# A change to a kernel

A Trainium2 kernel in raw Bass. Each change is traced through the code before it is run; then its result is given, and at the end why.

## The inputs

The reference program's inputs, by name, type and shape:

~~~text
x: float32 [32, 256, 64]
adj: float32 [256, 256]
L0_gnn_weight: float32 [320, 64]
L0_gnn_bias: float32 [64]
L1_gnn_Wh: float32 [8, 64, 128]
L1_gnn_bh: float32 [8, 128]
L1_gnn_W_out: float32 [1024, 64]
L1_gnn_b_out: float32 [64]
~~~

## The kernel

This version passes the check below. Parts that the changes do not touch are left out, as marked.

~~~python
import concourse.bass as bass
from concourse import mybir
from contextlib import ExitStack
P = 128
NEG_INF = 1e16
SLOPE = 0.01
# ... lines 7 to 15 stand in the diff
    B, N, K = x.shape
    HEADS, _, D = wh.shape
    T = N // P
    NM = l0_w.shape[0] // K
    CB = 8
    CHUNKS = B // CB
    PAIRS = CB // 2
    BK = CB * K
    ctx = ExitStack()
    with ctx:
        def sb(name, shape, dt=F32):
            return ctx.enter_context(nc.sbuf_tensor(name, shape, dt))
        def sem(name):
            return ctx.enter_context(nc.semaphore(name))
        bank = [ctx.enter_context(nc.psum_tensor(f"bank{i}", [P, 512], F32)) for i in range(8)]
        ident = sb("ident", [P, P])
        adj_raw = sb("adj_raw", [P, T, N])
        neg_adj = sb("neg_adj", [P, T, N])
        adj_t = sb("adj_t", [P, T, N])
        l0_raw = sb("l0_raw", [P, NM, K])
# ... lines 36 to 43 stand in the diff
        xs = sb("xs", [P, B, T, K])
        xb = sb("xb", [P, 2, CB, T, K])
        hn = sb("hn", [P, 2, T, CB, K])
        sq = sb("sq", [P, T, CB, K])
        ln_sum = sb("ln_sum", [P, CB * T])
        ln_mean = sb("ln_mean", [P, CB * T])
        ln_var = sb("ln_var", [P, CB * T])
# ... lines 51 to 61 stand in the diff
        nmax = sb("nmax", [P, 2, T])
# ... lines 63 to 70 stand in the diff
        m_u = sb("m_u", [P, T, N])
        m_msk = sb("m_msk", [P, T, N])
        m_nv = sb("m_nv", [P, T, N])
        m_nmax = sb("m_nmax", [P, T])
        m_dd = sb("m_dd", [P, T, N])
        m_pt = sb("m_pt", [P, T, N])
# ... lines 77 to 83 stand in the diff
        s_ident0 = sem("ident_zeroed")
        s_const = sem("constants_ready")
        s_w_mix = sem("conv_weights_steps")
        s_negadj = sem("neg_adj_ready")
        s_adj_tp = sem("adj_transposed")
        s_adj_t = sem("adj_t_in_sbuf")
        s_ln = sem("layernorm_step_vector")
        s_ln_m = sem("layernorm_mean")
        s_ln_sq = sem("layernorm_squares")
        s_ln_std = sem("layernorm_std")
        s_hn = sem("layernorm_ready")
        s_xb = sem("residual_with_bias")
        s_pt = sem("pairs_transposed")
        s_pt_sb = sem("pairs_in_sbuf")
# ... lines 98 to 109 stand in the diff
        h_nv = sem("head_masked_max_done")
        h_dd = sem("head_shifted_scores")
        h_st = sem("head_shifted_transposed")
# ... lines 113 to 122 stand in the diff
        m_hv_s = sem("mix_values_in_sbuf")
        m_sc = sem("mix_scores_done")
        m_us = sem("mix_scores_weighted")
        m_mk = sem("mix_mask_done")
        m_nvs = sem("mix_masked_max_done")
        m_dds = sem("mix_shifted_scores")
        m_st = sem("mix_shifted_transposed")
        m_pts = sem("mix_exp_done")
        m_av = sem("mix_applied")
        m_rss = sem("mix_reciprocal")
        m_os_first = sem("mix_output_read_out")
        m_os = sem("mix_output_steps")
        m_y = sem("mix_output_ready")
        s_out = sem("outputs_stored")
        s_apart = sem("apart")
        def slot(b, p, lag):
            q = p - lag
            g = b
            if q < 0:
                q += len(SLOTS)
                g = b - 1
            if SLOTS[q] == MIX:
                g = g - 1
            if type(g) is int and not 0 <= g < B:
                return None
            return SLOTS[q], g
        def heads(h, g):
            return g * HEADS + (h + 1)
        def mixes(g):
            return g + 2
        def rounds(eng, engine, body, mix_sems):
            for s in mix_sems:
                eng.sem_inc(s, 1)
            body(0)
            with nc.Fori(1, B, engines=[engine]) as b:
                body(b)
            body(B)
        def apart(eng):
            eng.sem_inc(s_apart, 1)
        block = ctx.enter_context(nc.Block())
        @block.sync
        def _(sp):
            xv = x.rearrange("b (p t) k -> p b (t k)", t=T)
            xd = xs[:, :, :, :].rearrange("p b t k -> p b (t k)")
            sp.dma_start(adj_raw[:, :, :], adj.rearrange("(p t) m -> p t m", t=T)).then_inc(s_ld_adj, 16)
            for c in range(CHUNKS):
                sp.dma_start(xd[:, c * CB:(c + 1) * CB, :], xv[:, c * CB:(c + 1) * CB, :]).then_inc(s_ld_x[c], 16)
            ov = out.rearrange("b (p t) k -> p b (t k)", t=T)
            def store(g):
                sp.wait_ge(m_y, g + 1)
                sp.dma_start(ov[:, bass.ds(g, 1), :], xd[:, bass.ds(g, 1), :]).then_inc(s_out, 16)
            with nc.Fori(0, B, engines=[mybir.EngineType.SP]) as g:
                store(g)
            sp.wait_ge(s_out, 16 * B)
        @block.gpsimd
        def _(pool):
            lw = l0_w.rearrange("(m k) o -> k m o", k=K)
# ... lines 180 to 198 stand in the diff
                    pool.wait_ge(s_x1, T * (c - 1))
                pool.tensor_tensor(xb[:, c % 2, :, :, :].rearrange("p b t k -> p (b t) k"),
# ... lines 201 to 209 stand in the diff
                    if h == MIX:
                        pool.wait_ge(m_nvs, mixes(g))
                        apart(pool)
                        for t in range(T):
                            last = pool.tensor_scalar(m_dd[:, t, :], m_nv[:, t, :], -1.0, m_nmax[:, t:t + 1],
                                                      ALU.mult, ALU.add)
                        last.then_inc(m_dds, 1)
                        continue
                    pool.wait_ge(h_nv, heads(h, g))
                    if not (type(g) is int and heads(h, g) <= 2):
                        pool.wait_ge(h_st, heads(h, g) - 2)
                    apart(pool)
                    for t in range(T):
# ... lines 223 to 229 stand in the diff
                act.wait_ge(s_ln, 4 * n + 2)
                act.activation(sq[:, :, :, :], hn[:, n % 2, :, :, :], ACT.Square).then_inc(s_ln_sq, 1)
                act.wait_ge(s_ln, 4 * n + 3)
                act.activation(ln_std[:, :], ln_var[:, :], ACT.Sqrt, scale=1.0 / K, bias=eps[:, :]).then_inc(s_ln_std, 1)
            def adj_copy():
                act.wait_ge(s_adj_tp, 1)
                act.activation(adj_t[:, :, :].rearrange("p t n -> p (t n)"), bank[0][:, :], ACT.Copy).then_inc(s_adj_t, 1)
            def conv_act(c):
                for i in range(2):
                    act.wait_ge(s_pt, 2 * c + i + 1)
                    if c >= 1 and i == 0:
                        act.wait_ge(s_cm, 3 * T * c)
                    act.activation(pair_t[:, 2 * i:2 * i + 2, :].rearrange("p a n -> p (a n)"), bank[i][:, :],
                                   ACT.Copy).then_inc(s_pt_sb, 1)
                for t in range(T):
                    act.wait_ge(s_cm, 3 * T * c + t + 1)
                    act.activation(conv_c[:, t, :], bank[2 + t][:, :], ACT.Copy).then_inc(s_cm_sb, 1)
                for t in range(T):
                    act.wait_ge(s_cm, 3 * T * c + T + t + 1)
                    act.activation(conv_d[:, t, :], bank[4 + t][:, :], ACT.Copy).then_inc(s_cm_sb, 1)
            act.wait_ge(s_const, 5)
            adj_copy()
            ln_act(0)
            ln_act(1)
            for c in range(CHUNKS):
# ... lines 255 to 280 stand in the diff
                            act.wait_ge(m_st, mixes(g))
                            act.activation(m_pt[:, :, :].rearrange("p t n -> p (t n)"), ST[:, :], ACT.Exp).then_inc(m_pts, 1)
                        else:
                            act.wait_ge(h_st, heads(h, g))
                            if not (type(g) is int and heads(h, g) <= 2):
                                act.wait_ge(h_av, heads(h, g) - 2)
                            act.activation(pt[:, h % 2, :, :].rearrange("p t n -> p (t n)"), ST[:, :], ACT.Exp)\
                               .then_inc(h_pt, 1)
                    if av is not None and av[0] != MIX:
# ... lines 290 to 310 stand in the diff
            for r in range(2):
                q = slice(r * K, (r + 1) * K)
                dve.tensor_tensor(conv_w[q, 0, q], l0_raw[q, 0, :], l0_sum[q, :], ALU.subtract)
                dve.tensor_tensor(conv_w[q, 1, q], l0_raw[q, 1, :], l0_raw[q, 3, :], ALU.add)
                dve.tensor_scalar(conv_w[q, 2, q], l0_sum[q, :], 2.0, None, ALU.mult).then_inc(s_w_mix, 1)
            dve.wait_ge(s_ld_adj, 16)
            for t in range(T):
                last = dve.tensor_scalar(neg_adj[:, t, :].rearrange("p (s q) -> p s q", s=T),
                                         adj_raw[:, t, :].rearrange("p (q s) -> p s q", s=T), -1.0, None, ALU.mult)
            last.then_inc(s_negadj, 1)
            def layernorm(n, c):
                src = xs[:, c * CB:(c + 1) * CB, :, :].rearrange("p b t k -> p t b k")
                dst = hn[:, n % 2, :, :, :].rearrange("p t b k -> p (t b) k")
                sqv = sq[:, :, :, :].rearrange("p t b k -> p (t b) k")
                def wide(a):
                    return a[:, :].unsqueeze(2).broadcast_to([P, CB * T, K])
                dve.tensor_reduce(ln_sum[:, :].rearrange("p (t b) -> p t b", t=T), src, AX.X, ALU.add).then_inc(s_ln, 1)
                dve.wait_ge(s_ln, 4 * n + 1)
                dve.tensor_scalar(ln_mean[:, :], ln_sum[:, :], 1.0 / K, None, ALU.mult).then_inc(s_ln_m, 1)
                dve.wait_ge(s_ln_m, n + 1)
                dve.tensor_tensor(hn[:, n % 2, :, :, :], src,
                                  wide(ln_mean).rearrange("p (t b) k -> p t b k", t=T), ALU.subtract).then_inc(s_ln, 1)
                dve.wait_ge(s_ln_sq, n + 1)
                dve.tensor_reduce(ln_var[:, :], sqv, AX.X, ALU.add).then_inc(s_ln, 1)
# ... lines 335 to 341 stand in the diff
                    dve.wait_ge(s_pt, 2 * (c - 1))
                layernorm(c, c)
            first_norm(0)
            first_norm(1)
            for c in range(CHUNKS):
                for t in range(T):
                    dve.wait_ge(s_cm, 3 * T * c + 2 * T + t + 1)
                    dve.wait_ge(s_xb, c + 1)
                    dve.tensor_tensor(xs[:, c * CB:(c + 1) * CB, t, :],
                                      bank[6 + t][:, :].rearrange("p (b k) -> p b k", b=CB),
# ... lines 352 to 362 stand in the diff
                dve.tensor_scalar(msk_, u_, 0.0, NEG_INF, ALU.is_equal, ALU.mult).then_inc(s_m, 1)
                dve.wait_ge(s_m, count)
                apart(dve)
                for t in range(T):
                    q = slice(t * N, (t + 1) * N)
                    last = dve.tensor_tensor_reduce(nv_[:, q], msk_[:, q], u_[:, q], 1.0, 3e38, ALU.add, ALU.min,
                                                    nmax_[:, t:t + 1])
# ... lines 370 to 419 stand in the diff
                            weigh(SC[:, :], *flat, m_nmax, m_us, m_mk, m_nvs, mixes(g))
                        else:
                            dve.wait_ge(h_sc, heads(h, g))
                            if not (type(g) is int and heads(h, g) <= 2):
# ... lines 424 to 429 stand in the diff
            pe.wait_ge(s_const, 5)
            pe.wait_ge(s_ld_adj, 16)
            for s in range(T):
                for t in range(T):
                    last = pe.transpose(bank[0][:, s * N + t * P:s * N + (t + 1) * P],
                                        adj_raw[:, t, s:N:T], ident[:, :])
            last.then_inc(s_adj_tp, 1)
            def conv(c):
                pe.wait_ge(s_hn, c + 1)
                for i in range(2):
# ... lines 440 to 443 left out
                    for a in range(2):
                        for t in range(T):
                            g = 2 * (2 * i + a)
                            last = pe.transpose(bank[i][:, a * N + t * P:a * N + (t + 1) * P],
                                                hn[:, c % 2, t, g:g + 2, :].rearrange("p b k -> p (b k)"), ident[:, :])
                    last.then_inc(s_pt, 1)
                for step, (source, w) in enumerate([(None, 2), (conv_c, 1), (conv_d, 0)]):
                    for t in range(T):
                        out_bank = bank[2 + 2 * step + t]
                        if step < 2 and c >= 1:
                            pe.wait_ge(s_cm_sb, 2 * T * (c - 1) + T * step + t + 1)
                        if step == 2 and c >= 1:
                            pe.wait_ge(s_x1, T * (c - 1) + t + 1)
                        if source is not None:
                            pe.wait_ge(s_cm_sb, 2 * T * c + T * step)
                            for m in range(T):
                                pe.matmul(out_bank[:, :], adj_t[:, m, t * P:(t + 1) * P], source[:, m, :],
                                          start=(m == 0), stop=False, skip_group_check=True)
                        for a in range(PAIRS):
                            if step == 0:
                                pe.wait_ge(s_pt_sb, 2 * c + a // 2 + 1)
                            if step == 0 and c == 0:
                                pe.wait_ge(s_w_mix, 3)
                            last = pe.matmul(out_bank[:, a * P:(a + 1) * P], pair_t[:, a, t * P:(t + 1) * P],
                                             conv_w[:, w, :], start=(source is None and a == 0),
                                             stop=(a == PAIRS - 1), skip_group_check=True)
# ... lines 470 to 487 stand in the diff
                    user = slot(b, p, back)
                    if user is not None and user[0] == MIX:
                        pe.wait_ge(s_mix, mixes(user[1]))
                    elif user is not None:
                        pe.wait_ge(s_head, heads(*user))
# ... lines 493 to 507 stand in the diff
                        pe.wait_ge(m_dds if mix else h_dd, mixes(g) if mix else heads(h, g))
                        free(b, p, LAG_ST, h_pt, m_pts)
                        src = m_dd if mix else dd[:, h % 2, :, :]
                        for s in range(T):
                            for t in range(T):
                                last = pe.transpose(ST[:, s * N + t * P:s * N + (t + 1) * P],
                                                    src[:, t, s * P:(s + 1) * P], ident[:, :])
                        last.then_inc(m_st if mix else h_st, 1)
# ... lines 516 to 559 stand in the diff
                                  start=(h == 0), stop=(h == HEADS - 1), skip_group_check=True).then_inc(h_wo, 1)
            rounds(pe, mybir.EngineType.PE, attend, [m_tr, m_sc, m_st, m_av])
_INS = ["x", "adj", "L0_gnn_weight", "L0_gnn_bias", "L1_gnn_Wh", "L1_gnn_bh", "L1_gnn_W_out", "L1_gnn_b_out"]
_OUTS = [((32, 256, 64), "float32")]
def kernel(**inputs):
    import numpy as _np
    import concourse.bacc as _bacc
    from concourse import mybir as _mybir
    from concourse.bass_utils import run_bass_kernel_spmd as _run
    nc = _bacc.Bacc("TRN2", target_bir_lowering=False, num_devices=1)
# ... lines 570 to 574 left out
    for i, (shape, dtype) in enumerate(_OUTS):
# ... lines 576 to 581 left out
~~~

## The check

Each version is built for the chip and then run in the instruction-level simulator with its race detector on. The run must end, and the outputs must be finite and agree with the reference within bounds. A version can fail by a data race, a semaphore race, a deadlock, NaN or inf, wrong values, a read of memory that it has not written, or a refusal by the build. The simulator fills memory that was never written with NaN and refuses most reads of bytes that still belong to an earlier tile. The race detector takes semaphore waits and drains, with what follows from them, as order. Queue order serves between TensorE's matmuls and transposes, except in the row-tile case below; on another engine it does not order a compute instruction's write after an earlier compute instruction's read, whatever the distance. It also counts as data races, when nothing orders them, two engines on one PSUM bank and 32-partition quadrant, reads included; two matmuls from different row tiles of one tiling mode into one bank and quadrant; and two Pool instructions in which different Q7 cores both read or both write the same 16 partitions, the cores being counted from each operand's start partition. A wait on an engine's compute instruction covers its earlier compute instructions. Most reads of SBUF or PSUM bytes last written under another tensor's name are refused, padding included.

## Change 1, to the kernel above

~~~diff
--- before.py
+++ after.py
@@ -7,9 +7,10 @@
 EPS = 1e-5
 MIX = "mix"
 SLOTS = [0, 1, 2, 3, 4, MIX, 5, 6, 7]
-LAG_ST, LAG_AV, LAG_CT, LAG_WO = 2, 3, 4, 5
+LAG_ST, LAG_AV, LAG_ZT, LAG_WO = 2, 3, 4, 5
 def graph_block(nc, x, adj, l0_w, l0_b, wh, bh, w_out, b_out, out):
     F32 = mybir.dt.float32
+    F32R = mybir.dt.float32r
     ALU = mybir.AluOpType
     ACT = mybir.ActivationFunctionType
     AX = mybir.AxisListType
@@ -36,8 +37,13 @@
         l0_sum = sb("l0_sum", [P, K])
         conv_w = sb("conv_w", [P, 3, P])
         l0_bias = sb("l0_bias", [P, K])
-        head_w = sb("head_w", [K, HEADS, D])
-        head_b = sb("head_b", [P, HEADS, D])
+        head_w = sb("head_w", [P, HEADS, D])
+        head_wt = sb("head_wt", [D, HEADS, 2, K])
+        head_b_rows = sb("head_b_rows", [HEADS, D])
+        head_b = sb("head_b", [D, HEADS])
+        head_hi = sb("head_hi", [P, HEADS, D], F32R)
+        head_lo = sb("head_lo", [P, HEADS, D], F32R)
+        gram = sb("gram", [P, HEADS, P], F32R)
         out_w = sb("out_w", [P, HEADS, K])
         out_b = sb("out_b", [P, K])
         eps = sb("eps", [P, 1])
@@ -51,11 +57,15 @@
         ln_std = sb("ln_std", [P, CB * T])
         ln_rs = sb("ln_rs", [P, CB * T])
         pair_t = sb("pair_t", [P, PAIRS, N])
-        conv_c = sb("conv_c", [P, T, BK])
-        conv_d = sb("conv_d", [P, T, BK])
-        x_t = sb("x_t", [K, B, N])
-        ht = sb("ht", [D, 2, N])
-        hv = sb("hv", [P, 4, T, D + 1])
+        conv_cd = sb("conv_cd", [P, 2, T, BK])
+        conv_c, conv_d = conv_cd[:, 0, :, :], conv_cd[:, 1, :, :]
+        z_two = [conv_cd[:, :, :, :].rearrange("p a t (b k) -> p (a t b k)", k=K),
+                 xb[:, :, :, :, :].rearrange("p a b t k -> p (a b t k)")]
+        z_two = [a.rearrange("p (t b r k) -> p t b r k", t=T, b=CB, r=2) for a in z_two]
+        z = sb("z", [P, B, T, K + 1])
+        zt_hi = sb("zt_hi", [P, B, N], F32R)
+        zt_lo = sb("zt_lo", [P, B, N], F32R)
+        y = sb("y", [P, 2, N], F32R)
         u = sb("u", [P, 2, T, N])
         msk = sb("msk", [P, 2, T, N])
         nv = sb("nv", [P, 2, T, N])
@@ -63,8 +73,10 @@
         dd = sb("dd", [P, 2, T, N])
         pt = sb("pt", [P, 2, T, N])
         rs = sb("rs", [P, 2, T])
-        cat = sb("cat", [P, 2, T, D])
-        catl = sb("catl", [P, 2, T, D])
+        pz = sb("pz", [P, 2, T, K])
+        pz_parts = sb("pz_parts", [P, 2, T, 2, K], F32R)
+        pzt = sb("pzt", [P, 2, N], F32R)
+        cat_raw = sb("cat_raw", [D, 2, N])
         cat_t = sb("cat_t", [D, 2, N])
         m_ht = sb("m_ht", [K, N])
         m_hv = sb("m_hv", [P, T, K + 1])
@@ -77,7 +89,7 @@
         m_rs = sb("m_rs", [P, T])
         m_o = sb("m_o", [P, T, K])
         m_l = sb("m_l", [P, T, K])
-        HT, HV, SC, ST, AV, CT, WO = bank[0], bank[1], bank[2], bank[3], bank[4], bank[5], bank[6]
+        Y, HV, SC, ST, AV, CT, WO, ZT = bank
         s_ld_x = [sem(f"x_loaded{c}") for c in range(CHUNKS)]
         s_ld_adj = sem("adj_loaded")
         s_ld_w = sem("weights_loaded")
@@ -98,12 +110,20 @@
         s_cm = sem("conv_matmuls")
         s_cm_sb = sem("conv_in_sbuf")
         s_x1 = sem("x1_ready")
+        s_two = sem("layernorm_doubled")
         s_xt = sem("graphs_transposed")
-        s_xt_sb = sem("graphs_t_in_sbuf")
-        h_ht = sem("head_proj_done")
-        h_ht_sb = sem("head_ht_in_sbuf")
-        h_tr = sem("head_values_transposed")
-        h_hv = sem("head_values_in_sbuf")
+        s_xt_hi = sem("graphs_t_high")
+        s_xt_lo = sem("graphs_t_low")
+        s_wt = sem("head_weights_transposed")
+        s_wt_sb = sem("head_weights_t_in_sbuf")
+        s_w_hi = sem("head_weights_high")
+        s_w_lo = sem("head_weights_low")
+        s_gram = sem("gram_done")
+        s_gram_hi = sem("gram_high")
+        s_gram_lo = sem("gram_low")
+        h_y = sem("head_y_done")
+        h_y_hi = sem("head_y_high")
+        h_y_lo = sem("head_y_low")
         h_sc = sem("head_scores_done")
         h_u = sem("head_scores_weighted")
         h_msk = sem("head_mask_done")
@@ -113,10 +133,14 @@
         h_pt = sem("head_exp_done")
         h_av = sem("head_applied")
         h_rs = sem("head_reciprocal")
-        h_cat = sem("head_normalised")
+        h_pz = sem("head_normalised")
+        h_pz_hi = sem("head_normalised_high")
+        h_pz_lo = sem("head_normalised_low")
+        h_zt = sem("head_normalised_transposed")
+        h_zt_sb = sem("head_normalised_t_in_sbuf")
+        h_ct = sem("head_projected")
+        h_cat = sem("head_projected_with_bias")
         h_lk = sem("head_leaky")
-        h_ct = sem("head_cat_transposed")
-        h_ct_sb = sem("head_cat_t_in_sbuf")
         h_wo = sem("head_projected_out")
         m_ht_sb = sem("mix_ht_in_sbuf")
         m_tr = sem("mix_values_transposed")
@@ -180,19 +204,20 @@
             for r in range(2):
                 pool.dma_start(l0_raw[r * K:(r + 1) * K, :, :], lw).then_inc(s_ld_w, 16)
             pool.dma_start(l0_bias[:, :], l0_b.partition_broadcast(P)).then_inc(s_ld_w, 16)
-            pool.dma_start(head_w[:, :, :], wh.rearrange("h k d -> k h d")).then_inc(s_ld_w, 16)
-            pool.dma_start(head_b[:, :, :], bh.partition_broadcast(P)).then_inc(s_ld_w, 16)
+            for r in range(2):
+                pool.dma_start(head_w[r * K:(r + 1) * K, :, :], wh.rearrange("h k d -> k h d")).then_inc(s_ld_w, 16)
+            pool.dma_start(head_b_rows[:, :], bh).then_inc(s_ld_w, 16)
             pool.dma_start(out_w[:, :, :], w_out.rearrange("(h d) o -> d h o", d=D)).then_inc(s_ld_w, 16)
             pool.dma_start(out_b[:, :], b_out.partition_broadcast(P)).then_inc(s_ld_w, 16)
             pool.memset(ident[:, :], 0.0).then_inc(s_ident0, 1)
             pool.memset(conv_w[:, :, :], 0.0).then_inc(s_const, 1)
             pool.memset(eps[:, :], EPS).then_inc(s_const, 1)
-            pool.memset(hv[:, :, :, D:D + 1], 1.0).then_inc(s_const, 1)
+            pool.memset(z[:, :, :, K:K + 1], 1.0).then_inc(s_const, 1)
             pool.memset(m_hv[:, :, K:K + 1], 1.0).then_inc(s_const, 1)
             pool.wait_ge(s_ident0, 1)
             pool.affine_select(out=ident[:, :], in_=ident[:, :], compare_op=ALU.not_equal, fill=1.0,
                                base=0, pattern=[[-1, P]], channel_multiplier=1).then_inc(s_const, 1)
-            pool.wait_ge(s_ld_w, 7 * 16)
+            pool.wait_ge(s_ld_w, 8 * 16)
             for c in range(CHUNKS):
                 pool.wait_ge(s_ld_x[c], 16)
                 if c >= 2:
@@ -201,9 +226,15 @@
                                    xs[:, c * CB:(c + 1) * CB, :, :].rearrange("p b t k -> p (b t) k"),
                                    l0_bias[:, :].unsqueeze(1).broadcast_to([P, CB * T, K]),
                                    ALU.add).then_inc(s_xb, 1)
-            def shift(b):
+            def attend(b):
                 for p in range(len(SLOTS)):
-                    now = slot(b, p, 0)
+                    now, av = (slot(b, p, k) for k in (0, LAG_AV))
+                    if av is not None and av[0] != MIX:
+                        h, g = av
+                        pool.wait_ge(h_pz_hi, heads(h, g))
+                        apart(pool)
+                        pool.tensor_tensor(pz_parts[:, h % 2, :, 1, :], pz[:, h % 2, :, :],
+                                           pz_parts[:, h % 2, :, 0, :].bitcast(F32), ALU.subtract).then_inc(h_pz_lo, 1)
                     if now is None:
                         continue
                     h, g = now
@@ -223,7 +254,7 @@
                         last = pool.tensor_scalar(dd[:, h % 2, t, :], nv[:, h % 2, t, :], -1.0,
                                                   nmax[:, h % 2, t:t + 1], ALU.mult, ALU.add)
                     last.then_inc(h_dd, 1)
-            rounds(pool, mybir.EngineType.Pool, shift, [m_dds])
+            rounds(pool, mybir.EngineType.Pool, attend, [m_dds])
         @block.scalar
         def _(act):
             def ln_act(n):
@@ -255,26 +286,52 @@
                 conv_act(c)
                 if c + 2 < CHUNKS:
                     ln_act(c + 2)
+            act.activation(head_hi[:, :, :], head_w[:, :, :], ACT.Copy).then_inc(s_w_hi, 1)
+            act.wait_ge(s_wt, 1)
+            for r in range(2):
+                act.activation(head_wt[:, :, r, :], bank[0][:, :].rearrange("d (h k) -> d h k", h=HEADS),
+                               ACT.Copy).then_inc(s_wt_sb, 1)
+            act.activation(head_b[:, :], bank[1][:, 0:HEADS], ACT.Copy).then_inc(s_wt_sb, 1)
+            for i in range(2):
+                act.wait_ge(s_gram, i + 1)
+                act.activation(gram[:, 4 * i:4 * i + 4, :].rearrange("p h k -> p (h k)"), bank[2 + i][:, :],
+                               ACT.Copy).then_inc(s_gram_hi, 1)
+            def doubled(c):
+                act.wait_ge(s_hn, CHUNKS + T * (c + 1))
+                if c >= 2:
+                    act.wait_ge(s_xt, PAIRS * (c - 1))
+                zc = z[:, c * CB:(c + 1) * CB, :, 0:K].rearrange("p b t k -> p t b k")
+                for r in range(2):
+                    act.activation(z_two[c % 2][:, :, :, r, :], zc, ACT.Copy).then_inc(s_two, 1)
             ln_act(CHUNKS)
             ln_act(CHUNKS + 1)
+            doubled(0)
+            doubled(1)
             for i in range(B // 2):
                 act.wait_ge(s_xt, i + 1)
-                act.activation(x_t[:, 2 * i:2 * i + 2, :].rearrange("k b n -> k (b n)"), bank[i % 2][0:K, :],
-                               ACT.Copy).then_inc(s_xt_sb, 1)
+                act.activation(zt_hi[:, 2 * i:2 * i + 2, :].rearrange("k b n -> k (b n)"), bank[i % 2][:, :],
+                               ACT.Copy).then_inc(s_xt_hi, 1)
                 if i % PAIRS == PAIRS - 1 and i // PAIRS + 2 < CHUNKS:
                     ln_act(CHUNKS + i // PAIRS + 2)
+                    doubled(i // PAIRS + 2)
             def attend(b):
                 for p in range(len(SLOTS)):
-                    now, st, av, ct = (slot(b, p, k) for k in (0, LAG_ST, LAG_AV, LAG_CT))
+                    now, st, av, zt = (slot(b, p, k) for k in (0, LAG_ST, LAG_AV, LAG_ZT))
                     if now is not None and now[0] == MIX:
                         act.wait_ge(h_wo, heads(HEADS - 1, now[1]))
                         act.activation(m_ht[:, :], WO[0:K, 0:N], ACT.Copy).then_inc(m_ht_sb, 1)
                     elif now is not None:
                         h, g = now
-                        act.wait_ge(h_ht, heads(h, g))
+                        act.wait_ge(h_y, heads(h, g))
                         if not (type(g) is int and heads(h, g) <= 2):
                             act.wait_ge(h_sc, heads(h, g) - 2)
-                        act.activation(ht[:, h % 2, :], HT[:, 0:N], ACT.Copy).then_inc(h_ht_sb, 1)
+                        act.activation(y[:, h % 2, :], Y[:, 0:N], ACT.Copy).then_inc(h_y_hi, 1)
+                    if zt is not None and zt[0] != MIX:
+                        h, g = zt
+                        act.wait_ge(h_zt, heads(h, g))
+                        if not (type(g) is int and heads(h, g) <= 2):
+                            act.wait_ge(h_ct, heads(h, g) - 2)
+                        act.activation(pzt[:, h % 2, :], ZT[:, 0:N], ACT.Copy).then_inc(h_zt_sb, 1)
                     if st is not None:
                         h, g = st
                         if h == MIX:
@@ -290,21 +347,26 @@
                         h, g = av
                         act.wait_ge(h_rs, heads(h, g))
                         if not (type(g) is int and heads(h, g) <= 2):
-                            act.wait_ge(h_lk, heads(h, g) - 2)
-                        for t in range(T):
-                            last = act.activation(cat[:, h % 2, t, :], AV[:, t * (D + 1):t * (D + 1) + D], ACT.Copy,
+                            act.wait_ge(h_pz_lo, heads(h, g) - 2)
+                        for t in range(T):
+                            last = act.activation(pz[:, h % 2, t, :], AV[:, t * (K + 1):t * (K + 1) + K], ACT.Copy,
                                                   scale=rs[:, h % 2, t:t + 1])
-                        last.then_inc(h_cat, 1)
-                    if ct is not None and ct[0] != MIX:
-                        h, g = ct
+                        last.then_inc(h_pz, 1)
+                        if not (type(g) is int and heads(h, g) <= 2):
+                            act.wait_ge(h_zt, heads(h, g) - 2)
+                        act.wait_ge(h_pz, heads(h, g))
+                        act.activation(pz_parts[:, h % 2, :, 0, :], pz[:, h % 2, :, :], ACT.Copy).then_inc(h_pz_hi, 1)
+                    if zt is not None and zt[0] != MIX:
+                        h, g = zt
                         act.wait_ge(h_ct, heads(h, g))
                         if not (type(g) is int and heads(h, g) <= 2):
-                            act.wait_ge(h_wo, heads(h, g) - 2)
-                        act.activation(cat_t[:, h % 2, :], CT[:, 0:N], ACT.Copy).then_inc(h_ct_sb, 1)
+                            act.wait_ge(h_lk, heads(h, g) - 2)
+                        act.activation(cat_raw[:, h % 2, :], CT[:, 0:N], ACT.Identity, bias=head_b[:, h:h + 1])\
+                           .then_inc(h_cat, 1)
             rounds(act, mybir.EngineType.Activation, attend, [m_ht_sb, m_pts])
         @block.vector
         def _(dve):
-            dve.wait_ge(s_ld_w, 7 * 16)
+            dve.wait_ge(s_ld_w, 8 * 16)
             dve.wait_ge(s_const, 5)
             dve.tensor_tensor(l0_sum[:, :], l0_raw[:, 2, :], l0_raw[:, 4, :], ALU.add).then_inc(s_w_mix, 1)
             dve.wait_ge(s_w_mix, 1)
@@ -335,7 +397,13 @@
                 dve.wait_ge(s_ln_std, n + 1)
                 dve.reciprocal(ln_rs[:, :], ln_std[:, :]).then_inc(s_ln, 1)
                 dve.wait_ge(s_ln, 4 * n + 4)
-                dve.scalar_tensor_tensor(dst, dst, 0.0, wide(ln_rs), ALU.max, ALU.mult).then_inc(s_hn, 1)
+                if n < CHUNKS:
+                    dve.scalar_tensor_tensor(dst, dst, 0.0, wide(ln_rs), ALU.max, ALU.mult).then_inc(s_hn, 1)
+                    return
+                for t in range(T):
+                    dve.scalar_tensor_tensor(z[:, c * CB:(c + 1) * CB, t, 0:K], hn[:, n % 2, t, :, :], 0.0,
+                                             ln_rs[:, t * CB:(t + 1) * CB].unsqueeze(2).broadcast_to([P, CB, K]),
+                                             ALU.max, ALU.mult).then_inc(s_hn, 1)
             def first_norm(c):
                 dve.wait_ge(s_ld_x[c], 16)
                 if c >= 2:
@@ -352,11 +420,24 @@
                                       xb[:, c % 2, :, t, :], ALU.add).then_inc(s_x1, 1)
                 if c + 2 < CHUNKS:
                     first_norm(c + 2)
+            dve.wait_ge(s_w_hi, 1)
+            dve.tensor_tensor(head_lo[:, :, :], head_w[:, :, :], head_hi[:, :, :].bitcast(F32), ALU.subtract).then_inc(s_w_lo, 1)
+            for i in range(2):
+                dve.wait_ge(s_gram_hi, i + 1)
+                part = gram[K:P, 4 * i:4 * i + 4, :].rearrange("p h k -> p (h k)")
+                dve.tensor_tensor(part, bank[2 + i][K:P, :], part.bitcast(F32), ALU.subtract).then_inc(s_gram_lo, 1)
+            def low_parts(c):
+                for i in range(c * PAIRS, (c + 1) * PAIRS):
+                    dve.wait_ge(s_xt_hi, i + 1)
+                    dve.tensor_tensor(zt_lo[:, 2 * i:2 * i + 2, :].rearrange("k b n -> k (b n)"), bank[i % 2][:, :],
+                                      zt_hi[:, 2 * i:2 * i + 2, :].bitcast(F32).rearrange("k b n -> k (b n)"),
+                                      ALU.subtract).then_inc(s_xt_lo, 1)
             for c in range(CHUNKS):
                 dve.wait_ge(s_x1, T * (c + 1))
-                if c >= 2:
-                    dve.wait_ge(s_xt, PAIRS * (c - 1))
                 layernorm(CHUNKS + c, c)
+                if c >= 1:
+                    low_parts(c - 1)
+            low_parts(CHUNKS - 1)
             def weigh(scores, u_, msk_, nv_, nmax_, s_u, s_m, s_n, count):
                 dve.tensor_tensor(u_, scores, neg_adj[:, :, :].rearrange("p t n -> p (t n)"), ALU.mult).then_inc(s_u, 1)
                 dve.wait_ge(s_u, count)
@@ -370,50 +451,39 @@
                 last.then_inc(s_n, 1)
             def attend(b):
                 for p in range(len(SLOTS)):
-                    now, av = (slot(b, p, k) for k in (0, LAG_AV))
-                    if av is not None:
+                    now, av, zt = (slot(b, p, k) for k in (0, LAG_AV, LAG_ZT))
+                    if now is not None and now[0] != MIX:
+                        h, g = now
+                        dve.wait_ge(h_y_hi, heads(h, g))
+                        low = y[K:P, h % 2, :]
+                        dve.tensor_tensor(low, Y[K:P, 0:N], low.bitcast(F32), ALU.subtract).then_inc(h_y_lo, 1)
+                    if av is not None and av[0] != MIX:
                         h, g = av
-                        if h == MIX:
-                            dve.wait_ge(m_av, mixes(g))
-                            dve.reciprocal(m_rs[:, :], AV[:, K:T * (K + 1):K + 1]).then_inc(m_rss, 1)
-                            dve.wait_ge(m_rss, mixes(g))
-                            for t in range(T):
-                                last = dve.scalar_tensor_tensor(m_o[:, t, :], AV[:, t * (K + 1):t * (K + 1) + K],
-                                                                m_rs[:, t:t + 1], out_b[:, :], ALU.mult, ALU.add)
-                            last.then_inc(m_os_first, 1)
-                            dve.wait_ge(m_os_first, mixes(g))
-                            dve.scalar_tensor_tensor(m_l[:, :, :], m_o[:, :, :], SLOPE, m_o[:, :, :],
-                                                     ALU.mult, ALU.max).then_inc(m_os, 1)
-                            dve.wait_ge(m_os, mixes(g))
-                            here = xs[:, bass.ds(g, 1), :, :].rearrange("p b t k -> p (b t) k")
-                            dve.tensor_tensor(here, m_l[:, :, :], here, ALU.add).then_inc(m_y, 1)
-                        else:
-                            dve.wait_ge(h_av, heads(h, g))
-                            if not (type(g) is int and heads(h, g) <= 2):
-                                dve.wait_ge(h_cat, heads(h, g) - 2)
-                            dve.reciprocal(rs[:, h % 2, :], AV[:, D:T * (D + 1):D + 1]).then_inc(h_rs, 1)
+                        dve.wait_ge(h_av, heads(h, g))
+                        if not (type(g) is int and heads(h, g) <= 2):
+                            dve.wait_ge(h_pz, heads(h, g) - 2)
+                        dve.reciprocal(rs[:, h % 2, :], AV[:, K:T * (K + 1):K + 1]).then_inc(h_rs, 1)
+                    if av is not None and av[0] == MIX:
+                        g = av[1]
+                        dve.wait_ge(m_av, mixes(g))
+                        dve.reciprocal(m_rs[:, :], AV[:, K:T * (K + 1):K + 1]).then_inc(m_rss, 1)
+                        dve.wait_ge(m_rss, mixes(g))
+                        for t in range(T):
+                            last = dve.scalar_tensor_tensor(m_o[:, t, :], AV[:, t * (K + 1):t * (K + 1) + K],
+                                                            m_rs[:, t:t + 1], out_b[:, :], ALU.mult, ALU.add)
+                        last.then_inc(m_os_first, 1)
+                        dve.wait_ge(m_os_first, mixes(g))
+                        dve.scalar_tensor_tensor(m_l[:, :, :], m_o[:, :, :], SLOPE, m_o[:, :, :],
+                                                 ALU.mult, ALU.max).then_inc(m_os, 1)
+                        dve.wait_ge(m_os, mixes(g))
+                        here = xs[:, bass.ds(g, 1), :, :].rearrange("p b t k -> p (b t) k")
+                        dve.tensor_tensor(here, m_l[:, :, :], here, ALU.add).then_inc(m_y, 1)
                     if now is not None:
                         h, g = now
                         if h == MIX:
                             dve.wait_ge(m_tr, mixes(g))
-                            dve.tensor_copy(m_hv[:, :, 0:K], HV[:, 0:T * K].rearrange("p (t k) -> p t k", t=T)).then_inc(m_hv_s, 1)
-                        else:
-                            dve.wait_ge(h_tr, heads(h, g))
-                            if not (type(g) is int and heads(h, g) <= 4):
-                                dve.wait_ge(h_av, heads(h, g) - 4)
-                            dve.tensor_tensor(hv[:, h % 4, :, 0:D], HV[:, 0:T * D].rearrange("p (t d) -> p t d", t=T),
-                                              head_b[:, h, :].unsqueeze(1).broadcast_to([P, T, D]),
-                                              ALU.add).then_inc(h_hv, 1)
-                    if av is not None and av[0] != MIX:
-                        h, g = av
-                        dve.wait_ge(h_cat, heads(h, g))
-                        if not (type(g) is int and heads(h, g) <= 2):
-                            dve.wait_ge(h_ct, heads(h, g) - 2)
-                        dve.scalar_tensor_tensor(catl[:, h % 2, :, :], cat[:, h % 2, :, :], SLOPE, cat[:, h % 2, :, :],
-                                                 ALU.mult, ALU.max).then_inc(h_lk, 1)
-                    if now is not None:
-                        h, g = now
-                        if h == MIX:
+                            dve.tensor_copy(m_hv[:, :, 0:K], HV[:, 0:T * K].rearrange("p (t k) -> p t k", t=T))\
+                               .then_inc(m_hv_s, 1)
                             dve.wait_ge(m_sc, mixes(g))
                             dve.wait_ge(m_dds, mixes(g) - 1)
                             flat = [a[:, :, :].rearrange("p t n -> p (t n)") for a in (m_u, m_msk, m_nv)]
@@ -424,6 +494,13 @@
                                 dve.wait_ge(h_dd, heads(h, g) - 2)
                             flat = [a[:, h % 2, :, :].rearrange("p t n -> p (t n)") for a in (u, msk, nv)]
                             weigh(SC[:, :], *flat, nmax[:, h % 2, :], h_u, h_msk, h_nv, heads(h, g))
+                    if zt is not None and zt[0] != MIX:
+                        h, g = zt
+                        dve.wait_ge(h_cat, heads(h, g))
+                        if not (type(g) is int and heads(h, g) <= 2):
+                            dve.wait_ge(h_wo, heads(h, g) - 2)
+                        dve.scalar_tensor_tensor(cat_t[:, h % 2, :], cat_raw[:, h % 2, :], SLOPE, cat_raw[:, h % 2, :],
+                                                 ALU.mult, ALU.max).then_inc(h_lk, 1)
             rounds(dve, mybir.EngineType.DVE, attend, [m_hv_s, m_us, m_mk, m_nvs, m_rss, m_os_first, m_os])
         @block.tensor
         def _(pe):
@@ -470,18 +547,30 @@
                         last.then_inc(s_cm, 1)
             for c in range(CHUNKS):
                 conv(c)
+            pe.wait_ge(s_x1, T * CHUNKS)
+            for h in range(HEADS):
+                pe.transpose(bank[0][:, h * K:(h + 1) * K], head_w[0:K, h, :], ident[0:K, 0:K])
+            pe.transpose(bank[1][:, 0:HEADS], head_b_rows[:, :], ident[0:HEADS, 0:HEADS]).then_inc(s_wt, 1)
+            pe.wait_ge(s_wt_sb, 3)
+            for i in range(2):
+                for h in range(4 * i, 4 * i + 4):
+                    two = head_wt[:, h, :, :].rearrange("d r k -> d (r k)")
+                    last = pe.matmul(bank[2 + i][:, (h % 4) * P:(h % 4 + 1) * P], two, two, start=True, stop=True)
+                last.then_inc(s_gram, 1)
             for i in range(B // 2):
                 c = i // PAIRS
-                pe.wait_ge(s_hn, CHUNKS + c + 1)
+                pe.wait_ge(s_two, 2 * (c + 1))
                 if i >= 2:
-                    pe.wait_ge(s_xt_sb, i - 1)
+                    pe.wait_ge(s_xt_lo, i - 1)
                 for a in range(2):
                     for t in range(T):
                         g = 2 * (i % PAIRS) + a
-                        last = pe.transpose(bank[i % 2][0:K, a * N + t * P:a * N + (t + 1) * P],
-                                            hn[:, (CHUNKS + c) % 2, t, g, :], ident[:, :])
+                        last = pe.transpose(bank[i % 2][:, a * N + t * P:a * N + (t + 1) * P],
+                                            z_two[c % 2][:, t, g, :, :].rearrange("p r k -> p (r k)"), ident[:, :])
                 last.then_inc(s_xt, 1)
-            pe.wait_ge(s_xt_sb, B // 2)
+            pe.wait_ge(s_xt_lo, B // 2)
+            pe.wait_ge(s_gram_lo, 2)
+            pe.wait_ge(s_w_lo, 1)
             pe.wait_ge(s_negadj, 1)
             def free(b, p, lag, s_head, s_mix):
                 for back in (lag + 1, lag + 2):
@@ -493,15 +582,26 @@
                         return
             def attend(b):
                 for p in range(len(SLOTS)):
-                    now, st, av, ct, wo = (slot(b, p, k) for k in (0, LAG_ST, LAG_AV, LAG_CT, LAG_WO))
+                    now, st, av, zt, wo = (slot(b, p, k) for k in (0, LAG_ST, LAG_AV, LAG_ZT, LAG_WO))
                     if now is not None and now[0] != MIX:
                         h, g = now
                         if not (type(g) is int and heads(h, g) <= 1):
-                            pe.wait_ge(h_ht_sb, heads(h, g) - 1)
-                        apart(pe)
-                        pe.matmul(HT[:, 0:N], head_w[:, h, :],
-                                  x_t[:, bass.ds(g, 1), :].rearrange("k b n -> k (b n)"),
-                                  start=True, stop=True).then_inc(h_ht, 1)
+                            pe.wait_ge(h_y_lo, heads(h, g) - 1)
+                        for last_part, part in enumerate((zt_hi, zt_lo)):
+                            last = pe.matmul(Y[:, 0:N], gram[:, h, :],
+                                             part[:, bass.ds(g, 1), :].rearrange("k b n -> k (b n)"),
+                                             start=(last_part == 0), stop=(last_part == 1))
+                        last.then_inc(h_y, 1)
+                    if zt is not None and zt[0] != MIX:
+                        h, g = zt
+                        pe.wait_ge(h_pz_lo, heads(h, g))
+                        if not (type(g) is int and heads(h, g) <= 1):
+                            pe.wait_ge(h_zt_sb, heads(h, g) - 1)
+                        for t in range(T):
+                            last = pe.transpose(ZT[:, t * P:(t + 1) * P],
+                                                pz_parts[:, h % 2, t, :, :].bitcast(F32).rearrange("p r k -> p (r k)"),
+                                                ident[:, :])
+                        last.then_inc(h_zt, 1)
                     if st is not None:
                         h, g = st
                         mix = h == MIX
@@ -516,44 +616,53 @@
                     if av is not None:
                         h, g = av
                         mix = h == MIX
-                        w = (K if mix else D) + 1
                         pe.wait_ge(m_pts if mix else h_pt, mixes(g) if mix else heads(h, g))
-                        pe.wait_ge(m_hv_s if mix else h_hv, mixes(g) if mix else heads(h, g))
-                        free(b, p, LAG_AV, h_cat, m_os_first)
+                        if mix:
+                            pe.wait_ge(m_hv_s, mixes(g))
+                        free(b, p, LAG_AV, h_pz, m_os_first)
                         prob = m_pt if mix else pt[:, h % 2, :, :]
-                        val = m_hv if mix else hv[:, h % 4, :, :]
                         for t in range(T):
                             for s in range(T):
-                                last = pe.matmul(AV[:, t * w:(t + 1) * w], prob[:, s, t * P:(t + 1) * P],
-                                                 val[:, s, :], start=(s == 0), stop=(s == T - 1))
+                                val = m_hv[:, s, :] if mix else z[:, bass.ds(g, 1), s, :].rearrange("p b k -> p (b k)")
+                                last = pe.matmul(AV[:, t * (K + 1):(t + 1) * (K + 1)], prob[:, s, t * P:(t + 1) * P],
+                                                 val, start=(s == 0), stop=(s == T - 1))
                         last.then_inc(m_av if mix else h_av, 1)
-                    if now is not None:
+                    if zt is not None and zt[0] != MIX:
+                        h, g = zt
+                        pe.wait_ge(h_zt_sb, heads(h, g))
+                        if not (type(g) is int and heads(h, g) <= 1):
+                            pe.wait_ge(h_cat, heads(h, g) - 1)
+                        for last_part, part in enumerate((head_hi, head_lo)):
+                            last = pe.matmul(CT[:, 0:N], part[:, h, :], pzt[:, h % 2, :],
+                                             start=(last_part == 0), stop=(last_part == 1))
+                        last.then_inc(h_ct, 1)
+                    if now is not None and now[0] == MIX:
+                        g = now[1]
+                        pe.wait_ge(m_ht_sb, mixes(g))
+                        pe.wait_ge(m_hv_s, mixes(g) - 1)
+                        apart(pe)
+                        for t in range(T):
+                            last = pe.transpose(HV[:, t * K:(t + 1) * K], m_ht[:, t * P:(t + 1) * P], ident[0:K, 0:K])
+                        last.then_inc(m_tr, 1)
+                        free(b, p, 0, h_u, m_us)
+                        apart(pe)
+                        for t in range(T):
+                            last = pe.matmul(SC[:, t * N:(t + 1) * N], m_ht[:, t * P:(t + 1) * P], m_ht[:, :],
+                                             start=True, stop=True)
+                        last.then_inc(m_sc, 1)
+                    elif now is not None:
                         h, g = now
-                        mix = h == MIX
-                        w = K if mix else D
-                        src = m_ht[:, :] if mix else ht[:, h % 2, :]
-                        pe.wait_ge(m_ht_sb if mix else h_ht_sb, mixes(g) if mix else heads(h, g))
-                        free(b, p, 0, h_hv, m_hv_s)
-                        apart(pe)
-                        for t in range(T):
-                            last = pe.transpose(HV[:, t * w:(t + 1) * w], src[:, t * P:(t + 1) * P], ident[0:w, 0:w])
-                        last.then_inc(m_tr if mix else h_tr, 1)
+                        pe.wait_ge(h_y_lo, heads(h, g))
                         free(b, p, 0, h_u, m_us)
                         for t in range(T):
-                            last = pe.matmul(SC[:, t * N:(t + 1) * N], src[:, t * P:(t + 1) * P], src,
-                                             start=True, stop=True)
-                        last.then_inc(m_sc if mix else h_sc, 1)
-                    if ct is not None and ct[0] != MIX:
-                        h, g = ct
-                        pe.wait_ge(h_lk, heads(h, g))
-                        if not (type(g) is int and heads(h, g) <= 1):
-                            pe.wait_ge(h_ct_sb, heads(h, g) - 1)
-                        for t in range(T):
-                            last = pe.transpose(CT[:, t * P:(t + 1) * P], catl[:, h % 2, t, :], ident[:, :])
-                        last.then_inc(h_ct, 1)
+                            for last_part, part in enumerate((zt_hi, zt_lo)):
+                                last = pe.matmul(SC[:, t * N:(t + 1) * N], y[:, h % 2, t * P:(t + 1) * P],
+                                                 part[:, bass.ds(g, 1), :].rearrange("k b n -> k (b n)"),
+                                                 start=(last_part == 0), stop=(last_part == 1))
+                        last.then_inc(h_sc, 1)
                     if wo is not None and wo[0] != MIX:
                         h, g = wo
-                        pe.wait_ge(h_ct_sb, heads(h, g))
+                        pe.wait_ge(h_lk, heads(h, g))
                         if h == 0:
                             pe.wait_ge(m_ht_sb, mixes(g) - 1)
                         pe.matmul(WO[0:K, 0:N], out_w[:, h, :], cat_t[:, h % 2, :],
~~~

### Trace

1. The hunks in order.
- `LAG_CT` becomes `LAG_ZT` (4); `F32R` is added.
- Buffers: `head_w` grows to 128 partitions; new `head_wt`, `head_b_rows`, `head_hi`, `head_lo`, `gram`; `head_b` becomes [D, HEADS].
- `conv_c` and `conv_d` become views of `conv_cd`; `z_two` aliases `conv_cd` and `xb`; new `z`, `zt_hi`, `zt_lo`, `y`; `x_t`, `ht`, `hv` go.
- `cat`, `catl` give way to `pz`, `pz_parts`, `pzt`, `cat_raw`.
- Banks: Y=0, HV=1, SC=2, ST=3, AV=4, CT=5, WO=6, ZT=7. Semaphores are renamed and added.
- Pool: eight weight DMAs, the ones column of `z`, the low part of `pz_parts`.
- ScalarE: `head_hi`, `head_wt`, `head_b`, `gram`, `doubled`, `zt_hi`, `y`, `pzt`, `pz`, `cat_raw`.
- VectorE: the second layernorm writes `z`; low parts; the wait on `s_xt` goes; leaky step into `cat_t`.
- TensorE: weight transposes, gram matmuls, transposes of `z_two`, new Y, ZT, AV, CT, SC steps.

2. Shapes. B=32, N=256, K=64, T=2, CB=8, CHUNKS=4, PAIRS=4, HEADS=8, NM=5. The old `transpose(CT[:, ...], catl[:, h % 2, t, :], ident[:, :])` and `out_w` as [P, HEADS, K] give D=128.

3. Does SBUF hold it? Bytes per partition:
- `ident` 512, three adjacency buffers 6144, `l0_raw` 1280, `l0_sum` 256, `conv_w` 1536, `l0_bias` 256: 9984.
- `head_w`, `head_wt`, `head_hi`, `head_lo`, `gram` 4096 each, `head_b_rows` 512, `head_b` 32, `out_w` 2048, `out_b` 256, `eps` 4: 23332.
- `xs` 16384, `xb` 8192, `hn` 8192, `sq` 4096, five `ln_*` 320, `pair_t` 4096, `conv_cd` 8192: 49472.
- `z` 16640, `zt_hi` and `zt_lo` 32768 each, `y` 2048: 84224.
- `u`, `msk`, `nv`, `dd`, `pt` 4096 each, `nmax`, `rs` 32, `pz` 1024, `pz_parts`, `pzt`, `cat_raw`, `cat_t` 2048 each: 29728.
- mix buffers: 1024 + 520 + 10240 + 16 + 1024 = 12824.
The total is 209564 bytes. The Trainium skill, "SBUF — State Buffer", puts the usable size near 208 KiB, 212992 bytes, after the descriptor scratch. The margin is about 3,200 bytes; rounding the few small or odd buffers up to 32 bytes costs under 200. It fits, narrowly.

4. DMA count. `l0_raw` 2, `l0_bias` 1, `head_w` 2, `head_b_rows`, `out_w`, `out_b` 1 each: 8, matching `8 * 16`.

5. Are the weights loaded before their new readers? ScalarE's `head_hi` copy has no wait of its own. VectorE waits `s_ld_w` at its start and later raises `s_ln`; ScalarE waits `s_ln` in `ln_act(0)`, earlier in its stream. TensorE waits `s_x1`, raised by VectorE. The order passes through both chains.

6. Banks 0 to 3 after the convolution. `pe.wait_ge(s_x1, T * CHUNKS)` is 8, the last residual add. It follows the step-2 matmuls, which waited `s_cm_sb` at 2·2·3+4 = 16, all ScalarE copies of chunk 3. So banks 0 to 5 are drained before the weight transposes. Gram matmuls wait `s_wt_sb` 3, which also frees banks 0 and 1 for the `z_two` transposes. Each gram matmul is its own group in 128 columns, so clearing the bank's bits loses no data. VectorE reads `bank[2 + i]` after `s_gram_hi` i+1, while ScalarE's next copy reads the other bank.

7. The aliases. `z_two[0]` is 2·2·512 = 2048 elements, equal to t·b·r·k = 2·8·2·64; `xb` likewise. They are views under the same names. `doubled(0)` waits `s_hn` at 4+2 = 6; that layernorm follows `dve.wait_ge(s_x1, T * (c + 1))` and uses the slot of `conv_cd`. Are TensorE's chunk-3 reads of `conv_cd` done? ScalarE has already waited `s_wt` 1, raised after `s_x1` reached 8, and that covers the last read of `xb` by VectorE too. For c=2, `s_xt` at 4 covers the transposes of chunk 0; for c=3, 8 covers chunk 1.

8. The removed wait on `s_xt`. It guarded TensorE's reads of `hn`, which now read `z_two`. `hn` slot n%2 was last read by VectorE's own scale step and ScalarE's square of n−2; the waits on `s_ln_m` and `s_ln_sq` in between cover both. The count of `s_hn` runs 4, then 6, 8, 10, 12, as `doubled` expects.

9. Does the prologue deadlock? ScalarE: gram copies, `ln_act(4)`, `ln_act(5)`, `doubled(0)`, `doubled(1)`, `zt_hi` 0 to 3, `ln_act(6)`, `doubled(2)`. VectorE: gram lows, layernorm 4, 5, `low_parts(0)`, layernorm 6, `low_parts(1)`. TensorE i=2 waits `s_xt_lo` 1 from `low_parts(0)`, reached after layernorm 5, which needs only `ln_act(5)`. i=4 waits `s_xt_lo` 3; i=6 waits 5, behind layernorm 6, whose `ln_act(6)` follows `zt_hi` 3. `low_parts(1)` needs `zt_hi` 4 to 7, behind `doubled(2)`, which needs `s_hn` 10 from layernorm 6 and `s_xt` 4. No cycle forms.

10. One middle slot, b=5, p=4: now=(4,5), st=(2,5), av=(1,5), zt=(0,5), wo=(7,4). TensorE order: Y, ZT, ST, AV, CT, SC, WO. ScalarE: `y`, `pzt`, exp, `pz`, `cat_raw`. VectorE: low `y`, `rs`, weigh, leaky. Pool: low `pz_parts`, shift. `rs` needs AV, which needs only the previous slot's exp; SC needs low `y`; weigh needs SC; `cat_raw` needs CT, which needs `pzt`. Every wait is met by an earlier item or slot.

11. Reuse of the two-slot buffers.
- `y`: ScalarE waits `h_sc` −2, which followed `h_y_lo`. Bank Y: `h_y_lo` −1 covers both readers.
- `pz`: `h_pz_lo` −2 follows `h_pz_hi`, covering ScalarE's own read.
- `pz_parts`: `h_zt` −2 precedes the high write, and Pool waits `h_pz_hi`.
- `pzt`: `h_ct` −2. ZT: `h_zt_sb` −1. CT: `h_cat` −1. `cat_raw`: `h_lk` −2. `cat_t`: `h_wo` −2.
- AV: `free` uses `h_pz`, after `h_rs`. HV: `m_hv_s` −1, preloaded to 1 for g=0.
- The in-place low of `y[K:P]` has both inputs at partition 64, one in PSUM.

12. Row tiles. The old projection contracted over 64 rows and carried `apart(pe)`; the Y, SC and CT matmuls now use 128 rows. The mix transposes into HV and the mix score matmuls keep rows 0 to 63, the same row tile.

13. Values. The old `ht` copy had no bias, so scores were x·W·Wᵀ·xᵀ. `gram` stacks G high over G low against doubled `zt`, giving G·zᵀ duplicated in both halves; `y` stacks high over low; G is symmetric, so the scores match. Attention rows sum to one, so adding `head_b` after projection equals the old bias on values. `pzt` stacks high over low against duplicated `head_hi` and `head_lo`, giving the full product.

14. Legality. All float32r matmuls pair float32r operands, written under that type; other readers use `bitcast(F32)`. Whether the builder accepts Pool's float32r output and accumulation without `skip_group_check`, the Trainium skill does not say; each new group is closed before another opens in its bank.

15. No certain fault appears. The riskiest new access is `doubled` overwriting `conv_cd` and `xb`, closed by `act.wait_ge(s_wt, 1)` behind `pe.wait_ge(s_x1, T * CHUNKS)`. The remaining risks are a build refusal over float32r or the narrow space margin. The forecast is a pass.

Verdict before the run: it passes the check (chance of passing: 62 in 100).

### Result

The version passed the check.

## Why change 1 passed

A near version deadlocked:

~~~text
DeadlockException: Deadlock detected!
simulate(): machine quiescent with 30 timeline(s) still parked — deadlock:
  core 0 I-105: parked on SemWait { wait: SyncWait { sync_type: semaphore, id: 122, ant_name: Some("x1_ready"), wait_mode: sem_ge_imm, wait_value: Some(2), wait_reg: None }, receive_overhead_ns: 35 }
  core 0 I-1321: parked on SemWait { wait: SyncWait { sync_type: semaphore, id: 116, ant_name: Some("layernorm_ready"), wait_mode: sem_ge_imm, wait_value: Some(1), wait_reg: None }, receive_overhead_ns: 12 }
[cut]
~~~

From that version to this one:

~~~diff
--- before.py
+++ after.py
@@ -376,6 +376,4 @@
                 dve.tensor_tensor(conv_w[q, 1, q], l0_raw[q, 1, :], l0_raw[q, 3, :], ALU.add)
                 dve.tensor_scalar(conv_w[q, 2, q], l0_sum[q, :], 2.0, None, ALU.mult).then_inc(s_w_mix, 1)
-            dve.wait_ge(s_w_hi, 1)
-            dve.tensor_tensor(head_lo[:, :, :], head_w[:, :, :], head_hi[:, :, :].bitcast(F32), ALU.subtract).then_inc(s_w_lo, 1)
             dve.wait_ge(s_ld_adj, 16)
             for t in range(T):
@@ -423,4 +421,6 @@
                 if c + 2 < CHUNKS:
                     first_norm(c + 2)
+            dve.wait_ge(s_w_hi, 1)
+            dve.tensor_tensor(head_lo[:, :, :], head_w[:, :, :], head_hi[:, :, :].bitcast(F32), ALU.subtract).then_inc(s_w_lo, 1)
             for i in range(2):
                 dve.wait_ge(s_gram_hi, i + 1)
~~~

The tight spot is the new weight preparation, which puts a ScalarE-to-VectorE wait beside the convolution pipeline. ScalarE issues the `head_hi` copy, with `.then_inc(s_w_hi, 1)`, only after its loop over `conv_act(c)`. That loop starts after `ln_act(0)`, whose `act.wait_ge(s_ln, 4 * n + 2)` needs VectorE's first layernorm.

The near version put `dve.wait_ge(s_w_hi, 1)` before `first_norm(0)`. VectorE then waits for ScalarE, and ScalarE waits for a layernorm that VectorE has not issued. The rule comes from the code: an engine stops at `wait_ge`, so a wait cannot be met by an increment that depends on that engine's later instructions.

The message shows two engines parked downstream of the cycle. I-1321 waits for `layernorm_ready` at 1, likely `pe.wait_ge(s_hn, c + 1)` with c=0. I-105 waits for `x1_ready` at 2, likely Pool's `T * (c - 1)` with c=2. The cut hides the pair itself.

This version places the wait and the `head_lo` subtraction after VectorE's convolution loop. By then VectorE has issued the `s_w_mix` steps, layernorms 0 to 3 and all 8 `s_x1` adds, everything ScalarE needs from it to reach the copy. The only consumer, `pe.wait_ge(s_w_lo, 1)`, comes later still. Float32r accuracy on a chip: not run.

The trace in hindsight. The trace never tested `dve.wait_ge(s_w_hi, 1)`, the line the near version broke. Step 9, the deadlock check, starts both engines at the gram step, just past it; steps 6, 7 and 11 closed the race risks.

Step 10, "Every wait is met by an earlier item or slot", holds: ScalarE's `pzt` copy waits on TensorE's ZT transposes, and VectorE's leaky step on `cat_raw`, earlier items of the same slot on other engines; no cycle results. Its claim that AV needs only the previous slot's exp is false: `free(b, p, LAG_AV, h_pz, m_os_first)` also makes it wait for the previous slot's `pz` copy. Step 7 gives the slot of `conv_cd` to the layernorm, which writes `hn` and `z`; it is `doubled(0)` that writes `conv_cd` through `z_two[0]`. The 209564-byte total recounts, with `l0_sum`, `ln_std` and `ln_rs` printed. The run settles float32r legality, groups without `skip_group_check`, and the space margin for this build.

To carry over. When a change adds a cross-engine wait early in an engine's stream, find where the producer's increment stands in its own stream and check that nothing before it needs work the waiting engine issues after the wait.
